# A change to a kernel

A Trainium2 kernel in raw Bass. Each change is traced through the code before it is run; then its result is given, and at the end why.

## The inputs

From the reference program:

~~~python
kernel_name = 'mk_seq_postln_d4_jaxref_r8_2ce64b'
~~~

The reference program's inputs, by name, type and shape:

~~~text
L0_attn_query: float32 [1, 2048, 128]
L0_attn_Wq: float32 [128, 128]
L0_attn_bq: float32 [128]
L0_attn_Wk: float32 [128, 128]
L0_attn_bk: float32 [128]
L0_attn_Wv: float32 [128, 128]
L0_attn_bv: float32 [128]
L0_attn_Wo: float32 [128, 128]
L0_attn_bo: float32 [128]
L0_ffn_router_w: float32 [8, 128]
L0_ffn_router_b: float32 [8]
L0_ffn_w1: float32 [8, 1024, 128]
L0_ffn_b1: float32 [8, 1024]
L0_ffn_w2: float32 [8, 128, 512]
L0_ffn_b2: float32 [8, 128]
L1_attn_Wq: float32 [128, 128]
L1_attn_bq: float32 [128]
L1_attn_Wk: float32 [128, 128]
L1_attn_bk: float32 [128]
L1_attn_Wv: float32 [128, 128]
L1_attn_bv: float32 [128]
L1_attn_Wo: float32 [128, 128]
L1_attn_bo: float32 [128]
L1_attn_decay_param: float32 []
L1_ffn_w1_w: float32 [512, 128]
L1_ffn_w1_s: float32 [512]
L1_ffn_w2_w: float32 [512, 128]
L1_ffn_w2_s: float32 [512]
L1_ffn_h1_w: float32 [512, 512]
L1_ffn_h1_s: float32 [512]
L1_ffn_h2_w: float32 [512, 512]
L1_ffn_h2_s: float32 [512]
L1_ffn_w3_w: float32 [128, 512]
L1_ffn_w3_s: float32 [128]
L2_attn_W_in: float32 [128, 256]
L2_attn_conv_x_w: float32 [4, 1, 128]
L2_attn_conv_x_b: float32 [128]
L2_attn_conv_z_w: float32 [4, 1, 128]
L2_attn_conv_z_b: float32 [128]
L2_attn_W_xdbl: float32 [128, 96]
L2_attn_W_dt: float32 [64, 128]
L2_attn_inv_dt: float32 [128]
L2_attn_D: float32 [128]
L2_attn_W_out: float32 [256, 128]
L2_attn_b_out: float32 [128]
L2_ffn_wqkv: float32 [2, 128, 1536]
L2_ffn_q_scale: float32 [2, 64]
L2_ffn_k_scale: float32 [2, 64]
L2_ffn_wo: float32 [2, 512, 128]
L2_ffn_ln_g: float32 [2, 128]
L2_ffn_ln_b: float32 [2, 128]
L2_ffn_w1: float32 [2, 128, 682]
L2_ffn_b1: float32 [2, 682]
L2_ffn_w2: float32 [2, 341, 128]
L2_ffn_b2: float32 [2, 128]
L3_attn_scaling: float32 [64]
L3_attn_qkv_w: float32 [1536, 128]
L3_attn_qkv_b: float32 [1536]
L3_attn_o_w: float32 [128, 1024]
L3_attn_o_b: float32 [128]
L3_ffn_w1_w: float32 [512, 128]
L3_ffn_w1_s: float32 [512]
L3_ffn_w2_w: float32 [512, 128]
L3_ffn_w2_s: float32 [512]
L3_ffn_h1_w: float32 [512, 512]
L3_ffn_h1_s: float32 [512]
L3_ffn_h2_w: float32 [512, 512]
L3_ffn_h2_s: float32 [512]
L3_ffn_w3_w: float32 [128, 512]
L3_ffn_w3_s: float32 [128]
~~~

## The kernel

This version passes the check below. Parts that the changes do not touch are left out, as marked.

~~~python
from contextlib import ExitStack
import numpy as np
import concourse.bass as bass
from concourse import mybir
F32 = mybir.dt.float32
BF16 = mybir.dt.bfloat16
F16 = mybir.dt.float16
I32 = mybir.dt.int32
U32 = mybir.dt.uint32
ALU = mybir.AluOpType
ACT = mybir.ActivationFunctionType
AX = mybir.AxisListType
T, P, NT, NB = 2048, 128, 16, 4
# ... lines 14 to 38 left out
        self.sem, self.base = sem, base
    def __call__(self, n):
        return self.sem, self.base + n
class Core:
# ... lines 43 to 47 left out
        self.X = sb("X", [P, NT, P])
# ... lines 49 to 61 left out
        self.PS = ctx.enter_context(nc.psum_tensor("PS", [P, 8, 512], F32))
# ... lines 63 to 65 left out
    def counter(self, name, n):
        if name not in self.sems:
            if self.retired:
                self.sems[name], self.raised[name] = self.retired.pop()
            else:
                self.sems[name], self.raised[name] = self.ctx.enter_context(self.nc.semaphore("s_" + name)), 0
        base = self.raised[name]
        self.raised[name] = base + n
        return Signal(self.sems[name], base)
# ... lines 75 to 80 left out
    def cb(self, name, a=0, b=None, p0=0, p1=P):
        o, w = BOFF[name]
        return self.CBB[p0:p1, o + a:o + (w if b is None else b)]
# ... lines 84 to 86 left out
    def bank(self, b, n=512, p0=0, p1=P):
# ... lines 88 to 100 left out
        self.cb, self.x, self.w2, self.cb2, self.cbb, self.wout, self.f1w, self.l2w, self.l3w, self.f3w = (
            k.counter("ld_" + n, 16) for n in names)
# ... lines 103 to 106 left out
        e.dma_start(k.CB[:, 0:c1], A["cb"][:, 0:c1]).then_inc(self.cb.sem, 16)
# ... lines 108 to 112 left out
        e.dma_start(k.CB[:, c1:], A["cb"][:, c1:]).then_inc(self.cb2.sem, 16)
# ... lines 114 to 203 left out
class LayerNorm:
    STEPS = 13
# ... lines 206 to 232 left out
    def dve_scale(self, e, b):
        k, n = self.k, self.group
        b0 = b + 1 - n
        at = self.STEPS * (b0 // n)
# ... lines 237 to 239 left out
        at = rsqrt(k, e, rs, var, 4 * n, b0 * 4, self.step, at + 1)
# ... lines 241 to 260 left out
class L0Attention:
# ... lines 262 to 267 left out
        tiles = lambda ap: ap.rearrange("p (t f) -> p t f", t=NT)
# ... lines 269 to 276 left out
        self.QT, self.CQT = wk(o, 2048), wk(o + 2048, 2048)
# ... lines 278 to 304 left out
        self.at = k.counter("l0_at", 4)
# ... lines 306 to 312 left out
        k, PS = self.k, self.k.PS
# ... lines 314 to 370 left out
        k, PS, c = self.k, self.k.PS, self.k.c
# ... lines 372 to 404 left out
    def dve(self, e):
        k, PS, c = self.k, self.k.PS, self.k.c
        self.xt.dve(e)
        for t in range(NT + 1):
            u = t - 1
            if t < NT:
                bk, sm = (2, 3, 0, 1)[t % 4], self.SM[t % 2]
# ... lines 412 to 445 left out
        for t in range(NT + 1):
            if t < NT:
                nb = self.NUM[t % 3]
                for i in range(2):
                    n, half = 2 * t + i, nb[:, 144 * i:144 * i + 144]
                    e.wait_ge(*self.sine(n + 1))
                    e.scalar_tensor_tensor(out=half, in0=PS[:, 2 + n % 4, 144:288], scalar=c("cos", t, t + 1), in1=half, op0=ALU.mult, op1=ALU.add).then_inc(self.cosine.sem)
            if t:
                u = t - 1
                n2 = self.NUM[u % 3].rearrange("p (b f) -> p b f", b=2)
                den, nv = n2[:, :, 128:144], n2[:, :, 0:128].rearrange("p b (h d) -> p b h d", d=8)
# ... lines 457 to 481 left out
class Experts:
# ... lines 483 to 510 left out
        self.bias = k.counter("moe_biases", 2)
        self.zero = k.counter("moe_gates_zero", 1)
        self.logit = k.counter("moe_logits", 1)
        self.top = k.counter("moe_top", 46)
# ... lines 515 to 534 left out
        for src, o, n in ((W0[:, x * 1024:(x + 1) * 1024], 0, 256), (W0[:, 8192 + x * 512:8192 + (x + 1) * 512], 1024, 128)):
            yield src[:, part * n:(part + 1) * n], slice(o + part * n, o + (part + 1) * n)
    def pe(self, e):
        k, PS = self.k, self.k.PS
# ... lines 539 to 552 left out
        def first(i):
# ... lines 554 to 559 left out
            for half in range(2):
                bk, o = (i % 2, kb * 128) if not half else (2 + i % 3, 512 + kb * 128)
# ... lines 562 to 671 left out
        k, PS, c = self.k, self.k.PS, self.k.c
# ... lines 673 to 706 left out
    def gates(self, e):
        k, PS, c, top = self.k, self.k.PS, self.k.c, self.top
# ... lines 709 to 734 left out
        e.tensor_tensor(G, G, O1, ALU.add).then_inc(top.sem)
        e.wait_ge(*self.zero(1))
        e.wait_ge(*top(41))
        e.tensor_copy(GP[:, :, 0:8], G).then_inc(top.sem)
        e.wait_ge(*top(42))
        e.tensor_tensor(RG, G, GP[:, :, 0:8], ALU.subtract).then_inc(top.sem)
        e.wait_ge(*top(43))
        e.tensor_copy(GP[:, :, 32:40], RG).then_inc(top.sem)
        e.wait_ge(*top(44))
        e.tensor_tensor(RG, RG, GP[:, :, 32:40], ALU.subtract).then_inc(top.sem)
        e.wait_ge(*top(45))
        e.tensor_copy(GP[:, :, 64:72], RG).then_inc(top.sem)
    def pool(self, e):
        self.begin.meet(e)
        e.memset(self.GP, 0.0).then_inc(self.zero.sem)
# ... lines 750 to 755 left out
class DecayAttention:
# ... lines 757 to 762 left out
        tiles = lambda ap: ap.rearrange("p (t f) -> p t f", t=NT)
        self.w = k.W2[:, 520:1032]
        self.QT, self.KT = wk(0, 2048), wk(2048, 2048)
# ... lines 766 to 792 left out
    def pe(self, e):
        k, PS, w = self.k, self.k.PS, self.w
# ... lines 795 to 824 left out
        for b in range(NB + 1):
            if b < NB:
# ... lines 827 to 830 left out
                for j in range(4):
                    s_ = slice((4 * b + j) * 128, (4 * b + j + 1) * 128)
                    i = e.matmul(PS[:, 6 + b % 2, j * 128:(j + 1) * 128], self.KT[:, s_], self.QT[:, s_], start=True, stop=True)
# ... lines 834 to 855 left out
    def act(self, e):
# ... lines 857 to 861 left out
        e.activation(SC[:, 2:3], SC[:, 1:2], ACT.Exp).then_inc(self.dexp.sem)
# ... lines 863 to 865 left out
        e.activation(self.DT, c("expn"), ACT.Exp, scale=la).then_inc(self.dexp.sem)
        e.activation(self.DROW, c("trow"), ACT.Exp, scale=la).then_inc(self.dexp.sem)
        e.activation(SC[:, 6:7], c("scol"), ACT.Exp, scale=la).then_inc(self.dexp.sem)
        e.wait_ge(*self.dec(6))
        e.activation(SC[:, 7:8], SC[:, 9:10], ACT.Exp).then_inc(self.dexp.sem)
        for b in range(NB):
            tb = self.TM[b]
            e.wait_ge(*self.qk(5 * b + self.KNEG))
            e.activation(tb, tb, ACT.Exp).then_inc(self.kexp.sem)
        for p in range(8):
            tb = self.TM[p % 4]
            e.wait_ge(*self.kvs(3 * p + self.KN))
            e.activation(tb[:, 256:512], tb[:, 256:512], ACT.Exp).then_inc(self.kvexp.sem)
        for b in range(NB):
            e.wait_ge(*self.outs(b + 1))
            e.activation(self.OT[:, b * 512:(b + 1) * 512], k.bank(2 + b), ACT.Copy).then_inc(self.ot.sem)
        for b in range(NB):
            self.ln.act(e, b)
    def dve(self, e):
        k, PS, c, SC = self.k, self.k.PS, self.k.c, self.SC
# ... lines 886 to 901 left out
        for b in range(NB):
            s_, tb, at = slice(b * 512, (b + 1) * 512), self.TM[b], 5 * b
            e.wait_ge(*self.proj(2 * b + 1))
            e.tensor_scalar(self.QT[:, s_], k.bank(2 + 2 * b % 4), c("l1bq"), None, ALU.add).then_inc(self.qk.sem)
            if not b:
                e.wait_ge(*self.dexp(4))
            e.wait_ge(*self.qk(at + self.Q))
            e.tensor_tensor(self.QDT[:, s_].rearrange("p (c n) -> p c n", n=128), self.QT[:, s_].rearrange("p (c n) -> p c n", n=128),
                            self.DROW.unsqueeze(1).broadcast_to([P, 4, 128]), ALU.mult).then_inc(self.qk.sem)
            e.wait_ge(*self.proj(2 * b + 2))
            e.tensor_scalar(tb, k.bank(3 + 2 * b % 4), c("l1bk"), 0.0, ALU.add, ALU.min).then_inc(self.qk.sem)
            e.tensor_scalar(self.KT[:, s_], k.bank(3 + 2 * b % 4), c("l1bk"), 0.0, ALU.add, ALU.max).then_inc(self.qk.sem)
            e.wait_ge(*self.kexp(b + 1))
            e.wait_ge(*self.qk(at + self.KPOS))
            e.tensor_tensor(self.KT[:, s_], self.KT[:, s_], tb, ALU.add).then_inc(self.qk.sem)
        two = lambda ap: ap.rearrange("p (t f) -> p t f", t=2)
        bias = c("l1bkv").rearrange("p (s f) -> p s f", s=2)
        for p in range(10):
            if p < 8:
# ... lines 921 to 927 left out
                e.tensor_tensor(two(tb[:, 0:256]), p4[:, :, 0, :], bias[:, 0:1, :].broadcast_to([P, 2, 128]), ALU.add).then_inc(self.kvs.sem)
                e.tensor_tensor(self.V[:, 2 * p:2 * p + 2, :], p4[:, :, 1, :], bias[:, 1:2, :].broadcast_to([P, 2, 128]), ALU.add).then_inc(self.kvs.sem)
# ... lines 930 to 940 left out
            if p >= 2:
# ... lines 942 to 945 left out
                for j in range(2):
                    t = 2 * u + j
                    src = PS[:, u % 2, j * 128:(j + 1) * 128]
                    if t == 0:
                        e.tensor_copy(self.MS[:, 1, :], src).then_inc(self.state.sem)
                    elif t < NT - 1:
                        e.wait_ge(*self.state(t))
                        e.scalar_tensor_tensor(out=self.MS[:, t + 1, :], in0=self.MS[:, t, :], scalar=SC[:, 7:8], in1=src, op0=ALU.mult, op1=ALU.add).then_inc(self.state.sem)
        for b in range(NB):
# ... lines 955 to 957 left out
            e.tensor_tensor(four(self.PT[b % 2]), four(k.bank(6 + b % 2)), self.DT.unsqueeze(1).broadcast_to([P, 4, 128]), ALU.mult).then_inc(self.prob.sem)
# ... lines 959 to 962 left out
    def pool(self, e):
        k = self.k
        self.begin.meet(e)
        e.tensor_tensor(k.X[:, :, :], k.X[:, :, :], k.c("l1bo").unsqueeze(1).broadcast_to([P, NT, P]), ALU.add).then_inc(self.biased.sem)
class Ternary:
# ... lines 968 to 990 left out
    def pe(self, e):
        k, PS = self.k, self.k.PS
# ... lines 993 to 995 left out
        for n in range(32):
            b, ob, half = n // 8, n // 2 % 4, n % 2
            s_, o = slice(b * 512, (b + 1) * 512), half * 512 + ob * 128
# ... lines 999 to 1006 left out
        for n in range(32):
            layer, b, ob = n // 16, n // 4 % 4, n % 4
            s_ = slice(b * 512, (b + 1) * 512)
            wl, src = (self.h1, self.H1) if not layer else (self.h2, self.H2)
# ... lines 1011 to 1017 left out
            for kb in range(4):
                i = e.matmul(k.bank(2 + (n + 2) % 6), wl[:, kb, ob * 128:(ob + 1) * 128], src[:, kb, s_], start=kb == 0, stop=kb == 3)
# ... lines 1020 to 1029 left out
    def act(self, e):
# ... lines 1031 to 1034 left out
        for i in range(4):
            q = slice(i * 256, (i + 1) * 256)
            e.activation(self.WP[0][:, q], self.W[:, q], ACT.Copy).then_inc(self.wh.sem)
        for b in range(NB):
            s_ = slice(b * 512, (b + 1) * 512)
            self.xt.ready(e, b)
            e.activation(self.XP[0][:, s_], k.XT[:, s_], ACT.Copy).then_inc(self.xh.sem)
        for n in range(16):
# ... lines 1043 to 1046 left out
            e.activation(self.S1[n % 3], k.bank(2 + 2 * n % 6), ACT.Silu, scale=c(f + "s1", ob, ob + 1)).then_inc(self.silu.sem)
        for n in range(32):
            layer, b, ob = n // 16, n // 4 % 4, n % 4
            s_ = slice(b * 512, (b + 1) * 512)
            dst, sc = (self.H2, "h1") if not layer else (self.H1, "h2")
            e.wait_ge(*self.mid(n + 1))
            e.activation(dst[:, ob, s_], k.bank(2 + (n + 2) % 6), ACT.Gelu, scale=c(f + sc, ob, ob + 1)).then_inc(self.gelu.sem)
        for b in range(NB):
            self.ln.act(e, b)
    def dve(self, e):
        k, PS, c, f = self.k, self.k.PS, self.k.c, self.f
        self.xt.dve(e)
        self.begin.meet(e)
        for i in range(4):
            q = slice(i * 256, (i + 1) * 256)
            e.wait_ge(*self.wh(i + 1))
            e.tensor_tensor(self.WP[1][:, q], self.W[:, q], self.WP[0][:, q], ALU.subtract).then_inc(self.wl.sem)
        for b in range(NB):
            s_ = slice(b * 512, (b + 1) * 512)
# ... lines 1066 to 1072 left out
        for b in range(NB):
# ... lines 1074 to 1076 left out
            e.tensor_tensor(k.XB[:, :, :], four(PS[:, 2 + (b + 4) % 6, :]), c(f + "s3").unsqueeze(1).broadcast_to([P, 4, P]), ALU.mult).then_inc(self.scaled.sem)
# ... lines 1078 to 1081 left out
class Mamba:
    def __init__(self, k, ld, rows):
# ... lines 1084 to 1103 left out
        self.zero = k.counter("mb_zero", 5)
# ... lines 1105 to 1134 left out
    def pe(self, e):
        k, PS = self.k, self.k.PS
# ... lines 1137 to 1142 left out
        for b in range(NB + 1):
# ... lines 1144 to 1152 left out
            if b:
                u = b - 1
                s_ = slice(u * 512, (u + 1) * 512)
# ... lines 1156 to 1197 left out
        for b in range(NB):
# ... lines 1199 to 1205 left out
            for j in range(4):
                s_ = slice((4 * b + j) * 128, (4 * b + j + 1) * 128)
# ... lines 1208 to 1226 left out
    def rows_b(self, e, n, b):
# ... lines 1228 to 1230 left out
        e.matmul(self.k.bank(i % 2), self.k.cb("selB", n * 128, (n + 1) * 128), self.SPL[:, b * 512:(b + 1) * 512], start=True, stop=True).then_inc(self.selB.sem)
    def rows_c(self, e, n, b):
# ... lines 1233 to 1238 left out
        e.matmul(self.k.bank(2 + i % 2), self.k.cb("selC", n * 128, (n + 1) * 128), self.SPL[:, b * 512:(b + 1) * 512], start=True, stop=True).then_inc(self.selC.sem)
# ... lines 1240 to 1242 left out
    def act(self, e):
        k, c, PS = self.k, self.k.c, self.k.PS
        self.xt.act(e)
        self.begin.meet(e)
        for b in range(NB):
            e.wait_ge(*self.proj(b + 1))
            e.activation(self.PX[:, 1 + b * 512:1 + (b + 1) * 512], k.bank(2 + b), ACT.Copy).then_inc(self.xz.sem)
        n = 4
        for b in range(NB + 2):
            if b < NB:
                s_ = slice(b * 512, (b + 1) * 512)
                e.wait_ge(*self.conv(4 * b + 4))
                e.activation(self.U[:, s_], self.TMP[:, s_], ACT.Silu, bias=c("cxb")).then_inc(self.u.sem)
                e.wait_ge(*self.proj(5 + b))
                e.activation(self.PZ[:, 1 + b * 512:1 + (b + 1) * 512], k.bank(2 + n % 4), ACT.Copy).then_inc(self.xz.sem)
                n += 1
            if 1 <= b < NB + 1:
                u = b - 1
                s_ = slice(u * 512, (u + 1) * 512)
                e.wait_ge(*self.low(2 * u + 1))
                e.activation(self.LOW[0:64, s_], PS[0:64, 2 + n % 4, :], ACT.Copy).then_inc(self.part.sem)
                n += 1
                e.wait_ge(*self.low(2 * u + 2))
                e.activation(self.SPL[0:32, s_], PS[0:32, 2 + n % 4, :], ACT.Copy).then_inc(self.part.sem)
                n += 1
                e.wait_ge(*self.rem(u + 1))
                e.activation(self.SPL[32:64, s_], self.REM[0:32, s_], ACT.Copy).then_inc(self.part.sem)
                e.wait_ge(*self.part(4 * u + self.MD))
                e.activation(self.MID[0:32, s_], self.SPL[32:64, s_], ACT.Copy).then_inc(self.part.sem)
            if b >= 2:
                s_ = slice((b - 2) * 512, (b - 1) * 512)
                e.wait_ge(*self.rem2(b - 1))
                e.activation(self.SPL[64:96, s_], self.REM[0:32, s_], ACT.Copy).then_inc(self.part3.sem)
        e.wait_ge(*self.zero(5))
        for b in range(NB):
            e.wait_ge(*self.dt(b + 1))
            e.activation(self.E1[:, b * 512:(b + 1) * 512], k.bank(2 + b), ACT.Abs, bias=self.inv2).then_inc(self.dabs.sem)
        e.wait_ge(*self.dabs(4))
        e.activation(self.E1, self.E1, ACT.Exp, scale=-1.0).then_inc(self.dexp.sem)
        e.wait_ge(*self.dexp(1))
        for b in range(NB):
            s_ = slice(b * 512, (b + 1) * 512)
            e.activation(self.E2[:, s_], self.E1[:, s_], ACT.Ln, bias=c("ones", 0, 1)).then_inc(self.dln.sem)
# ... lines 1286 to 1294 left out
        e.activation(self.ZS, self.ZS, ACT.Silu, bias=c("czb")).then_inc(self.zs.sem)
        for b in range(NB):
            self.ln.act(e, b)
    def decay_of(self, e, n):
# ... lines 1299 to 1302 left out
        e.activation(self.DA[n % 2], self.DE, ACT.Exp, scale=-float(n + 1)).then_inc(self.decay.sem)
    def copy_c(self, e, n, b):
# ... lines 1305 to 1308 left out
        e.activation(self.CS[i % 4], self.k.bank(2 + i % 2), ACT.Copy).then_inc(self.cs.sem)
    def dve(self, e):
        k, c, PS = self.k, self.k.c, self.k.PS
        self.xt.dve(e)
        self.begin.meet(e)
        for src in (self.PX, self.PZ):
            e.memset(src[:, 0:1], 0.0).then_inc(self.zero.sem)
            e.memset(src[:, 2049:2051], 0.0).then_inc(self.zero.sem)
        e.tensor_scalar(self.inv2, c("invdt"), 2.0, None, ALU.mult).then_inc(self.zero.sem)
        e.wait_ge(*self.zero(4))
        for b in range(NB + 2):
# ... lines 1320 to 1322 left out
            if 1 <= b < NB + 1:
                u = b - 1
                s_ = slice(u * 512, (u + 1) * 512)
# ... lines 1326 to 1328 left out
            if b >= 2:
                u = b - 2
                s_ = slice(u * 512, (u + 1) * 512)
                e.wait_ge(*self.part(4 * u + self.PM))
                e.tensor_tensor(self.REM[0:32, s_], self.REM[0:32, s_], self.MID[0:32, s_], ALU.subtract).then_inc(self.rem2.sem)
        e.wait_ge(*self.zero(5))
# ... lines 1335 to 1339 left out
        for b in range(NB):
            s_ = slice(b * 512, (b + 1) * 512)
# ... lines 1342 to 1364 left out
        for b in range(NB):
            s_ = slice(b * 512, (b + 1) * 512)
# ... lines 1367 to 1371 left out
    def taps(self, e, dst, src, a, n, w, js, done, at):
        c = self.k.c
        for j in js:
            if not j:
                e.tensor_scalar(dst, src[:, a:a + n], c(w, 0, 1), None, ALU.mult).then_inc(done.sem)
            else:
                e.wait_ge(*done(at + j))
                e.scalar_tensor_tensor(out=dst, in0=src[:, a + j:a + j + n], scalar=c(w, j, j + 1), in1=dst, op0=ALU.mult, op1=ALU.add).then_inc(done.sem)
    def scale_in(self, e, n, b):
        i, s_ = 4 * n + b, slice(b * 512, (b + 1) * 512)
# ... lines 1382 to 1385 left out
    def pool(self, e):
# ... lines 1387 to 1390 left out
        e.tensor_tensor(k.X[:, :, :], k.X[:, :, :], k.c("bout").unsqueeze(1).broadcast_to([P, NT, P]), ALU.add).then_inc(self.biased.sem)
        for n in range(16):
            e.wait_ge(*self.scan(n + 1))
            for b in range(NB):
                i, s_ = 4 * n + b, slice(b * 512, (b + 1) * 512)
# ... lines 1396 to 1398 left out
class LocalAttention:
    STEPS = 15
    def __init__(self, k, ld, l):
        self.k, self.ld, self.l, self.begin = k, ld, l, Barrier(k)
        o0 = l * 3114
        self.wqkv = k.W0[:, o0:o0 + 1536]
        self.wo = k.W0[:, o0 + 1536:o0 + 2048].rearrange("p (k f) -> p k f", k=4)
        at = [0]
        def take(n):
            at[0] += n
            return k.wk(at[0] - n, n)
        heads = lambda ap, h: ap.rearrange("p (h n) -> p h n", h=h)
        self.CT = take(2048).rearrange("p (t s d) -> p t s d", t=NT, s=2)
        self.SN = take(2048).rearrange("p (t s d) -> p t s d", t=NT, s=2)
        self.QK = [take(1024) for _ in range(2)]
        self.RO = [take(1024) for _ in range(2)]
# ... lines 1415 to 1421 stand in the diff
        self.SS, self.RS = take(32)[:, 0:16], take(32)[:, 0:16]
# ... lines 1423 to 1429 stand in the diff
        self.vproj = k.counter("la_v_proj", 16)
        self.qk = k.counter("la_qk", 16)
        self.v = k.counter("la_v", 16)
        self.sq = k.counter("la_squares", 16)
        self.step = k.counter("la_norm_steps", 16 * self.STEPS)
# ... lines 1435 to 1441 stand in the diff
        self.rden = k.counter("la_rden", 16)
        self.prob = k.counter("la_probs", 32)
        self.ptr = k.counter("la_probs_turned", 32)
        self.ptr2 = k.counter("la_probs_turned_before", 30)
        self.pt = k.counter("la_probs_copied", 62)
        self.pv = k.counter("la_outputs", 16)
# ... lines 1448 to 1459 stand in the diff
            if i < NT:
                self.pe_project(e, i)
            if 4 <= i < NT + 4:
                self.pe_turn_probs(e, i - 4, 0)
            if i < NT:
                self.pe_values(e, i)
            if 4 <= i < NT + 4:
                self.pe_turn_probs(e, i - 4, 1)
            if 2 <= i < NT + 2:
                self.pe_scores(e, i - 2, 0)
# ... lines 1470 to 1483 left out
    def pe_project(self, e, t):
        k = self.k
        s_ = slice(t * 128, (t + 1) * 128)
# ... lines 1487 to 1494 left out
    def pe_values(self, e, t):
        k = self.k
        if t >= 5:
            e.wait_ge(*self.ott(t - 4))
        elif t >= 2:
            e.wait_ge(*self.v(t - 1))
        e.matmul(k.bank(6 + (t + 1) % 2), k.XT[:, t * 128:(t + 1) * 128], self.wqkv[:, 1024:1536], start=True, stop=True).then_inc(self.vproj.sem)
    def pe_turn_heads(self, e, t):
        k = self.k
        e.wait_ge(*self.rot(t + 1))
# ... lines 1505 to 1511 stand in the diff
    def turned(self, t, hg):
# ... lines 1513 to 1521 stand in the diff
            e.wait_ge(*self.exp(2 * t - 1))
        elif t >= 2:
# ... lines 1524 to 1536 stand in the diff
        px, bk = self.PX[t % 2], 2 + 2 * hg
        e.wait_ge(*self.prob(2 * t + hg + 1))
        if t + 1 + hg >= NT:
            e.wait_ge(*self.pt(self.turned(t - 1, hg)))
# ... lines 1541 to 1547 stand in the diff
        if t:
            for i in range(4):
                m = e.matmul(PS[64:128, bk + 1, i * 64:(i + 1) * 64], px[:, hg * 4 + i, 0:64], k.eye[:, 0:64], start=True, stop=True)
            m.then_inc(self.ptr2.sem)
    def pe_weigh(self, e, i):
        k, PS, t = self.k, self.k.PS, i - 4
        bk, v, before = 6 + i % 2, self.VV[t % 6], self.VV[(t - 1) % 6]
        if i >= 5:
            e.wait_ge(*self.added(i - 4))
        else:
            e.wait_ge(*self.v(4))
        for j in range(4):
            if j % 2 == 0:
                e.wait_ge(*self.pt(self.turned(t, j // 2)))
            for q in range(2):
                h = 2 * j + q
                m = e.matmul(PS[64 * q:64 * q + 64, bk, j * 128:(j + 1) * 128], v[:, h, :], self.PT[:, h, 0:128], start=True, stop=True)
            if t:
                for q in range(2):
                    h = 2 * j + q
                    m = e.matmul(PS[64 * q:64 * q + 64, bk, j * 128:j * 128 + 64], before[:, h, :], self.PT[:, h, 128:192], start=False, stop=True, skip_group_check=True)
        m.then_inc(self.pv.sem)
# ... lines 1570 to 1576 stand in the diff
            if 4 <= i:
                self.act_turn_probs(e, i - 4, 0)
            if i < NT:
                self.act_values(e, i)
            if 4 <= i:
                self.act_turn_probs(e, i - 4, 1)
            if 2 <= i < NT + 2:
                self.act_exp(e, i - 2, 0)
            if 4 <= i:
                self.act_weigh(e, i)
            if i < NT:
# ... lines 1588 to 1592 left out
    def act_project(self, e, t):
# ... lines 1594 to 1597 left out
        e.activation(self.QK[t % 2].rearrange("p (b n) -> p b n", b=2), self.k.PS[:, 0:2, :], ACT.Copy).then_inc(self.qk.sem)
    def act_values(self, e, t):
        if t >= 6:
            e.wait_ge(*self.pv(t - 4))
        e.wait_ge(*self.vproj(t + 1))
        e.activation(self.VV[t % 6], self.k.PS[:, 6 + (t + 1) % 2, :].rearrange("p (h d) -> p h d", h=8), ACT.Copy).then_inc(self.v.sem)
    def act_squares(self, e, t):
        if t >= 2:
            e.wait_ge(*self.turn(t - 1))
        e.wait_ge(*self.qk(t + 1))
        e.activation(self.RO[t % 2], self.QK[t % 2], ACT.Square).then_inc(self.sq.sem)
    def act_turn_heads(self, e, t):
        k = self.k
        if t >= 2:
# ... lines 1612 to 1621 stand in the diff
            e.wait_ge(*self.ptr(2 * (t - 1)))
            if t >= 3:
# ... lines 1624 to 1631 stand in the diff
        if t and not hg:
            e.wait_ge(*self.pv(t))
        e.wait_ge(*self.ptr(2 * t + hg + 1))
        e.activation(self.PT[:, hs, 0:128], k.bank(bk).rearrange("p (h n) -> p h n", h=4), ACT.Copy).then_inc(self.pt.sem)
        if t:
            e.wait_ge(*self.ptr2(2 * (t - 1) + hg + 1))
            e.activation(self.PT[64:128, hs, 128:192], k.PS[64:128, bk + 1, 0:256].rearrange("p (h n) -> p h n", h=4), ACT.Copy).then_inc(self.pt.sem)
    def act_weigh(self, e, i):
        t = i - 4
        if t:
            e.wait_ge(*self.out(t))
        e.wait_ge(*self.pv(t + 1))
        e.activation(self.OTT, self.k.bank(6 + i % 2), ACT.Copy).then_inc(self.ott.sem)
# ... lines 1645 to 1652 stand in the diff
        e.wait_ge(*self.table(8))
        if self.kept:
            e.wait_ge(*self.kept(16))
        for i in range(NT + 5):
            if 5 <= i:
                t = i - 5
                e.wait_ge(*self.out(t + 1))
                e.tensor_tensor(k.X[:, t, :], k.X[:, t, :], k.bank(6 + i % 2, 128), ALU.add).then_inc(self.added.sem)
            if 1 <= i <= NT:
                self.dve_normalise(e, i - 1)
            if 3 <= i < NT + 3:
                den = self.DEN[(i - 3) % 2]
                e.wait_ge(*self.exp(2 * (i - 3) + 2))
                e.reciprocal(den[:, 1, :], den[:, 0, :]).then_inc(self.rden.sem)
# ... lines 1667 to 1675 left out
    def dve_normalise(self, e, t):
        k, qk, ro, step = self.k, self.QK[t % 2], self.RO[t % 2], self.step
        at = self.STEPS * t
        e.wait_ge(*self.sq(t + 1))
        if t:
            e.wait_ge(*step(at))
        e.tensor_reduce(self.SS, ro.rearrange("p (h d) -> p h d", h=16), AX.X, ALU.add).then_inc(step.sem)
        e.wait_ge(*step(at + 1))
        e.tensor_scalar(self.SS, self.SS, 1e-24, None, ALU.max).then_inc(step.sem)
        at = rsqrt(k, e, self.RS, self.SS, 16, 32, step, at + 2)
        q4 = qk.rearrange("p (h d) -> p h d", h=16)
        e.wait_ge(*step(at))
        e.tensor_tensor(q4, q4, self.RS.unsqueeze(2).broadcast_to([P, 16, 64]), ALU.mult).then_inc(step.sem)
        e.wait_ge(*step(at + 1))
        four_ = lambda ap: ap.rearrange("p (s h d) -> p s h d", s=2, h=8)
        e.tensor_tensor(four_(ro), four_(qk), self.CT[:, t, :, :].unsqueeze(2).broadcast_to([P, 2, 8, 64]), ALU.mult).then_inc(step.sem)
    def dve_top(self, e, t, hg):
        lo = 0 if t else 64
        src = self.k.PS[:, 2 * hg:2 * hg + 2, 0:384].rearrange("p b (h n) -> p b h n", h=2)[:, :, :, lo:192]
# ... lines 1695 to 1701 stand in the diff
        tab = k.W1[:, 2560:5632].rearrange("p (s c t d) -> p s c t d", s=2, c=3, t=NT)
        e.wait_ge(*self.ld.l3w(16))
        for s in range(2):
            for hf in range(2):
                a, oh = self.l * 128 + s * 64 + hf * 32, 1 - hf
                scale = k.c("qks", a, a + 32).unsqueeze(1).broadcast_to([P, NT, 32])
                e.tensor_tensor(self.CT[:, :, s, hf * 32:hf * 32 + 32], tab[:, s, 0, :, :], scale, ALU.mult).then_inc(self.table.sem)
                e.tensor_tensor(self.SN[:, :, s, oh * 32:oh * 32 + 32], tab[:, s, 2 if oh == 0 else 1, :, :], scale, ALU.mult).then_inc(self.table.sem)
        e.wait_ge(*self.table(8))
        for i in range(1, NT + 3):
            if i <= NT:
# ... lines 1713 to 1718 left out
                for hf in range(2):
                    e.tensor_tensor(p5[:, :, :, hf, :], q5[:, :, :, 1 - hf, :],
                                    self.SN[:, t, :, hf * 32:hf * 32 + 32].unsqueeze(2).broadcast_to([P, 2, 8, 32]), ALU.mult).then_inc(self.sin.sem)
            if 3 <= i:
                t = i - 3
                px, den, lo = self.PX[t % 2], self.DEN[t % 2], 0 if t else 64
                e.wait_ge(*self.rden(t + 1))
                for hg in range(2):
                    hs = slice(hg * 4, hg * 4 + 4)
                    e.tensor_tensor(px[:, hs, lo:192], px[:, hs, lo:192], den[:, 1, hs].unsqueeze(2).broadcast_to([P, 4, 192 - lo]), ALU.mult).then_inc(self.prob.sem)
class LocalFeedForward:
# ... lines 1730 to 1760 left out
    def pe(self, e):
        k, PS = self.k, self.k.PS
# ... lines 1763 to 1777 left out
        for b in range(NB):
            s_ = slice(b * 512, (b + 1) * 512)
            e.wait_ge(*(self.hodd if b % 2 else self.heven)(b // 2 + 1))
            for kb, (off, w_) in enumerate(BLK3):
# ... lines 1782 to 1784 left out
                e.matmul(k.bank(self.bank_of(2 * n), p1=w_), self.w1[:, HID2 + off:HID2 + off + w_], self.HN[:, s_], start=True, stop=True).then_inc(self.gate.sem)
                if n >= 2:
                    e.wait_ge(*self.gated(n - 1))
                e.matmul(k.bank(self.bank_of(2 * n + 1), p1=w_), self.w1[:, off:off + w_], self.HN[:, s_], start=True, stop=True).then_inc(self.value.sem)
# ... lines 1789 to 1795 left out
    def act(self, e):
# ... lines 1797 to 1803 left out
        for b in (1, 3):
            for j in range(4):
                i = 4 * b + j
                m = e.activation(self.YF[:, b, j, :], k.PS[:, 2 + b, j * 128:(j + 1) * 128], ACT.Identity, scale=rs[:, i:i + 1], bias=off[:, i:i + 1])
            m.then_inc(self.odd.sem)
        for b in (0, 2):
            e.wait_ge(*self.turn(b + 1))
            e.activation(self.HN[:, b * 512:(b + 1) * 512], k.bank(6), ACT.Identity, scale=c("lg", l, l + 1), bias=c("lb", l, l + 1)).then_inc(self.heven.sem)
        for n in range(12):
# ... lines 1813 to 1817 left out
            e.activation(self.GE[n % 3][0:w_, :], k.bank(self.bank_of(2 * n), p1=w_), ACT.Gelu, bias=c("fb1", l * 6 + 3 + kb, l * 6 + 4 + kb, p1=w_)).then_inc(self.gelu.sem)
# ... lines 1819 to 1821 left out
    def dve(self, e):
        k, c, l, nr, PS = self.k, self.k.c, self.l, self.k.NR, self.k.PS
# ... lines 1824 to 1837 left out
        at = rsqrt(k, e, rs, var, 16, 0, self.step, 1)
        e.wait_ge(*self.step(at))
# ... lines 1840 to 1848 left out
        for b in range(NB):
            if b >= 2:
                e.wait_ge(*self.out(b - 1))
            for kb, (off, w_) in enumerate(BLK3):
# ... lines 1853 to 1855 left out
                e.scalar_tensor_tensor(out=self.FH[b % 2][0:w_, kb, :], in0=k.bank(self.bank_of(2 * n + 1), p1=w_), scalar=c("fb1", l * 6 + kb, l * 6 + kb + 1, p1=w_), in1=self.GE[n % 3][0:w_, :], op0=ALU.add, op1=ALU.mult).then_inc(self.gated.sem)
# ... lines 1857 to 1859 left out
            pv = four(PS[:, b % 2, :])
            if self.ln:
                self.ln.dve(e, b, pv)
            else:
                xs = k.X[:, 4 * b:4 * b + 4, :]
                e.tensor_tensor(xs, pv, xs, ALU.add).then_inc(self.added.sem)
    def pool(self, e):
# ... lines 1867 to 1872 left out
        if self.l:
            e.wait_ge(*self.kept(16))
            e.tensor_tensor(k.X[:, :, :], k.X[:, :, :], self.X5.rearrange("p (t f) -> p t f", t=NT), ALU.add).then_inc(self.summed.sem)
            e.wait_ge(*self.summed(1))
        row = k.c("fb2", self.l * 128, (self.l + 1) * 128)
        e.tensor_tensor(k.X[:, :, :], k.X[:, :, :], row.unsqueeze(1).broadcast_to([P, NT, P]), ALU.add).then_inc(self.biased.sem)
class LastConstants:
    def __init__(self, k, ld):
# ... lines 1881 to 1883 left out
        self.scale = self.SC[:, 5:6]
# ... lines 1885 to 1887 left out
    def act(self, e):
        SC = self.SC
        e.wait_ge(*self.onvector(3))
        e.activation(SC[:, 2:3], SC[:, 1:2], ACT.Exp).then_inc(self.onscalar.sem)
# ... lines 1892 to 1899 left out
    def pool(self, e):
        k, SC, done = self.k, self.SC, self.onpool
        heads = lambda ap: ap.rearrange("p (h d) -> p h d", d=64)
        e.wait_ge(*self.ld.l3w(16))
        e.tensor_copy(self.WK2.rearrange("p (h a d) -> p h a d", a=2, d=64), heads(self.wkv[:, 0:256]).unsqueeze(2).broadcast_to([P, 4, 2, 64])).then_inc(done.sem)
# ... lines 1905 to 1910 left out
        e.tensor_scalar(self.scale, SC[:, 4:5], 8.0 * 1.442695041, None, ALU.mult).then_inc(done.sem)
        qb = k.c("qb").rearrange("p (h i) -> p h i", i=2)
        e.wait_ge(*done(4))
        e.tensor_scalar(self.QBS[0:64, 0:8], qb[0:64, :, 0], self.scale[0:64, :], None, ALU.mult).then_inc(done.sem)
        e.wait_ge(*done(5))
        e.tensor_scalar(self.QBS[64:128, 0:8], qb[64:128, :, 1], self.scale[64:128, :], None, ALU.mult).then_inc(done.sem)
class Attention:
# ... lines 1918 to 1923 left out
    def __init__(self, k, ld, const, rows):
# ... lines 1925 to 1928 left out
        heads = lambda ap: ap.bitcast(F16).rearrange("p (g n) -> p g n", g=4)
        pair = lambda ap: ap.rearrange("p (a i n) -> p a i n", a=2, i=2)
        self.KH, self.KL = heads(wk(0, 4096)), heads(wk(4096, 4096))
# ... lines 1932 to 1947 left out
        self.NM = [k.NR[:, 1, 128 + i * 4:132 + i * 4].bitcast(BF16).rearrange("p (t h) -> p t h", h=2) for i in range(2)]
# ... lines 1949 to 1963 left out
        self.top = k.counter("l3_row_max", 32)
        self.row = k.counter("l3_max_rows", 32)
# ... lines 1966 to 1968 left out
        self.pv = k.counter("l3_pv", 512)
# ... lines 1970 to 1973 left out
        self.den = k.counter("l3_denominators", 32)
# ... lines 1975 to 2059 left out
    def pe_max(self, e, ji, u):
# ... lines 2061 to 2064 left out
        q, ts_, ks = self.QH[ji % 3], slice(t * 128, (t + 1) * 128), slice(n * 512, (n + 1) * 512)
# ... lines 2066 to 2073 left out
    def pe_row(self, e, ji):
        k, PS = self.k, self.k.PS
        e.wait_ge(*self.top(ji + 1))
# ... lines 2077 to 2082 left out
        for t in range(4):
            for i in range(2):
                m = e.matmul(PS[64 * i:64 * i + 64, 5, t * 128:(t + 1) * 128], self.NM[ji % 2][:, t, i:i + 1].broadcast_to([P, 64]), k.cb("identb"), start=True, stop=True)
        m.then_inc(self.row.sem)
    def pe_scores(self, e, ji, kt):
        k, g = self.k, self.JOBS[ji][1] // 2
        s_, n = slice(kt * 128, (kt + 1) * 128), 16 * ji + kt
        qh, ql, mx = self.QH[ji % 3], self.QL[ji % 3], self.MX[ji % 2]
        if not kt:
# ... lines 2092 to 2096 left out
        for j, (keys, queries) in enumerate(parts):
            for i in range(2):
                own = slice(64 * i, 64 * i + 64)
                m = e.matmul(k.bank(2 * (kt % 2) + i), keys[own, :], queries[own, :], start=j == 0, stop=j == 3)
        m.then_inc(self.score.sem)
    def pe_weigh(self, e, ji, kt):
        k, g = self.k, self.JOBS[ji][1] // 2
        if ji and not kt:
            e.wait_ge(*self.ou(ji))
        e.wait_ge(*self.exp(16 * ji + kt + 1))
        for i in range(2):
            m = e.matmul(k.PS[64 * i:64 * i + 64, 4, :], self.V[:, kt, g, :], self.PTB[kt // 2 % 2][:, kt % 2, i, :], start=kt == 0, stop=kt == NT - 1)
        m.then_inc(self.pv.sem)
    def pe_sum(self, e, ji):
# ... lines 2111 to 2120 left out
        m.then_inc(self.den.sem)
    def pe_products(self, e, b):
        PS = self.k.PS
# ... lines 2124 to 2130 left out
        PS = self.k.PS
# ... lines 2132 to 2168 left out
    def act_keys(self, e, n):
        k, c, g, b, bk = self.k, self.k.c, n // 4, n % 4, n % 4
        s_ = slice(b * 512, (b + 1) * 512)
        e.wait_ge(*self.kproj(n + 1))
        e.activation(self.KH[:, g, s_], k.bank(bk), ACT.Identity, bias=c("kb", g, g + 1)).then_inc(self.khigh.sem)
    def act_project(self, e, ji):
# ... lines 2175 to 2180 left out
        e.activation(self.QH[ji % 3], k.bank(5), ACT.Identity, scale=self.const.scale, bias=self.const.QBS[:, p:p + 1]).then_inc(self.qhigh.sem)
        e.activation(self.QF[ji % 2], k.bank(5), ACT.Identity, scale=self.const.scale, bias=self.const.QBS[:, p:p + 1]).then_inc(self.qf.sem)
    def act_row(self, e, ji):
# ... lines 2184 to 2186 left out
        e.activation(self.MX[ji % 2], self.k.bank(5), ACT.Copy).then_inc(self.rows.sem)
    def act_exp(self, e, ji, kt):
        n = 16 * ji + kt
        if n >= 4:
            e.wait_ge(*self.pv(n - 3))
            if kt % 2 == 0:
# ... lines 2193 to 2195 left out
        e.activation(self.PTB[kt // 2 % 2][:, kt % 2, :, :], self.k.PS[:, 2 * (kt % 2):2 * (kt % 2) + 2, :], ACT.Exp, scale=1.0 / 64).then_inc(self.exp.sem)
    def act_output(self, e, ji):
        if ji:
            e.wait_ge(*self.ot(ji))
        e.wait_ge(*self.pv(16 * ji + 16))
        e.activation(self.OU, self.k.bank(4), ACT.Copy).then_inc(self.ou.sem)
    def act_denominators(self, e, ji):
        e.wait_ge(*self.den(ji + 1))
        if ji:
            e.wait_ge(*self.dstored(16 * ji))
        e.activation(self.DN, self.k.bank(5), ACT.Copy).then_inc(self.dcopy.sem)
    def sp(self, e):
        for ji in range(31):
# ... lines 2209 to 2219 left out
            for i in range(2):
                e.dma_start(self.RC[64 * i:64 * i + 64, :], self.rdens[i:i + 1, :].broadcast_to([64, 512])).then_inc(self.rwide.sem, 16)
# ... lines 2222 to 2265 left out
    def dve_keys(self, e, n):
        k, g, b, bk = self.k, n // 4, n % 4, n % 4
        e.wait_ge(*self.khigh(n + 1))
        s_ = slice(b * 512, (b + 1) * 512)
        e.scalar_tensor_tensor(out=self.KL[:, g, s_], in0=k.bank(bk), scalar=k.c("kb", g, g + 1), in1=self.KH[:, g, s_], op0=ALU.add, op1=ALU.subtract).then_inc(self.klow.sem)
    def dve_values(self, e, t):
        k, n = self.k, 16 + t
        heads = lambda ap: ap.rearrange("p (g d) -> p g d", g=4)
        e.wait_ge(*self.vproj(t + 1))
        e.tensor_tensor(self.V[:, t, :, :], heads(k.bank(n % 4, 256)), heads(k.c("vb")), ALU.add).then_inc(self.v.sem)
# ... lines 2276 to 2280 left out
    def dve_max(self, e, ji, u):
        if ji >= 32:
            return
        if not u and ji >= 2:
            e.wait_ge(*self.top(ji - 1))
        e.wait_ge(*self.maxs(16 * ji + u + 1))
        e.tensor_reduce(self.PM[ji % 2][:, u // 4, :, u % 4], self.k.PS[:, 6:8, :], AX.X, ALU.max).then_inc(self.maxes.sem)
    def dve_top(self, e, ji):
# ... lines 2289 to 2291 left out
        e.tensor_reduce(self.NM[ji % 2], self.PM[ji % 2], AX.X, ALU.max, negate=True).then_inc(self.top.sem)
    def dve_sum(self, e, ji, g):
# ... lines 2294 to 2296 left out
        if not g and ji >= 2:
            e.wait_ge(*self.den(ji - 1))
# ... lines 2299 to 2314 left out
    def dve_last_invert(self, e):
        e.wait_ge(*self.den(32))
# ... lines 2317 to 2320 left out
    def pool(self, e):
# ... lines 2322 to 2324 left out
        e.tensor_tensor(k.X[:, :, :], k.X[:, :, :], k.c("ob").unsqueeze(1).broadcast_to([P, NT, P]), ALU.add).then_inc(self.biased.sem)
# ... lines 2326 to 2332 left out
    def pool_sum(self, e, ji, g):
# ... lines 2334 to 2336 left out
        if not g and ji >= 2:
            e.wait_ge(*self.den(ji - 1))
# ... lines 2339 to 2355 left out
def program(nc, A, out):
    ctx = ExitStack()
    with ctx:
# ... lines 2359 to 2381 left out
        def _(e):
# ... lines 2383 to 2391 left out
        def _(e):
# ... lines 2393 to 2395 left out
        def _(e):
# ... lines 2397 to 2399 left out
        def _(e):
# ... lines 2401 to 2403 left out
        def _(e):
# ... lines 2405 to 2419 left out
def lay_out(i):
# ... lines 2421 to 2475 left out
    for nm, o in (("selB", 0), ("selC", 16)):
# ... lines 2477 to 2502 left out
    half = np.arange(0, 64, 2, dtype=f)
# ... lines 2504 to 2523 left out
~~~

## The check

Each version is built for the chip and then run in the instruction-level simulator with its race detector on. The run must end, and the outputs must be finite and agree with the reference within bounds. A version can fail by a data race, a semaphore race, a deadlock, NaN or inf, wrong values, a read of memory that it has not written, or a refusal by the build. The simulator fills memory that was never written with NaN and refuses most reads of bytes that still belong to an earlier tile.

## Change 1, to the kernel above

~~~diff
--- before.py
+++ after.py
@@ -1415,7 +1415,7 @@
         self.PB = take(1024)
         self.VV = [heads(take(512), 8) for _ in range(6)]
         self.QT = [heads(take(512), 4) for _ in range(2)]
-        self.KZ = [heads(take(1024), 8) for _ in range(3)]
+        self.KT = take(4 * 576).rearrange("p (j n) -> p j n", j=4)
         self.PX = [heads(take(1536), 8) for _ in range(2)]
         self.PT = heads(take(1536), 8)
         self.OTT = take(512)
@@ -1423,7 +1423,7 @@
         self.NM = [take(8) for _ in range(2)]
         self.DEN = [heads(take(16), 2) for _ in range(2)]
         self.kept = k.counter("x_kept", 16) if l == 0 else None
-        self.zero = k.counter("la_zero", 5)
+        self.zero = k.counter("la_zero", 2)
         self.table = k.counter("la_tables", 8)
         self.xt = ShiftedTranspose(k)
         self.proj = k.counter("la_qk_proj", 16)
@@ -1435,7 +1435,8 @@
         self.sin = k.counter("la_sines", 32)
         self.rot = k.counter("la_rotated", 16)
         self.turn = k.counter("la_heads", 16)
-        self.heads = k.counter("la_heads_copied", 48)
+        self.heads = k.counter("la_heads_copied", 32)
+        self.wrapped = k.counter("la_keys_before_ring", 3)
         self.sim = k.counter("la_scores", 32)
         self.top = k.counter("la_row_max", 32)
         self.exp = k.counter("la_exp", 32)
@@ -1448,12 +1449,11 @@
         self.ott = k.counter("la_outputs_copied", 16)
         self.out = k.counter("la_products", 16)
         self.added = k.counter("la_added", 16)
-    HQ, HK0, HK1 = range(1, 4)
     def pe(self, e):
         self.begin.meet(e)
         self.xt.pe(e)
         e.wait_ge(*self.ld.l2w(16))
-        e.wait_ge(*self.zero(5))
+        e.wait_ge(*self.zero(2))
         for i in range(NT + 5):
             if 5 <= i:
                 self.pe_output(e, i)
@@ -1505,7 +1505,7 @@
         if t >= 3:
             e.wait_ge(*self.pt(self.turned(t - 3, 1)))
         elif t:
-            e.wait_ge(*self.heads(3 * t))
+            e.wait_ge(*self.heads(2 * t))
         for j in range(8):
             m = e.transpose(k.PS[:, 4 + j // 4, (j % 4) * 128:(j % 4 + 1) * 128], self.RO[t % 2][:, j * 128:(j + 1) * 128], k.eye)
         m.then_inc(self.turn.sem)
@@ -1513,9 +1513,11 @@
         return 4 * t + 2 * hg if t else hg + 1
     def pe_scores(self, e, t, hg):
         k, PS = self.k, self.k.PS
-        q, z, before = self.QT[t % 2], self.KZ[t % 3], self.KZ[(t - 1) % 3]
+        q, at = self.QT[t % 2], t % 4 * 128
         lo, bk = 0 if t else 64, 2 * hg
-        e.wait_ge(*self.heads(3 * t + self.HK1))
+        e.wait_ge(*self.heads(2 * t + 2))
+        if t % 4 == 0 and t:
+            e.wait_ge(*self.wrapped(t // 4))
         if not hg and t + 2 < NT:
             e.wait_ge(*self.qk(t + 3))
         elif not hg:
@@ -1524,13 +1526,15 @@
             e.wait_ge(*self.pt(self.turned(t - 2, 0)))
         elif t:
             e.wait_ge(*self.exp(2))
-        for i in range(4):
-            h = hg * 4 + i
-            b_, c0 = bk + i // 2, (i % 2) * 192
-            e.matmul(PS[:, b_, c0 + lo:c0 + 192], k.cb("identb"), k.cb("maskS", lo, 192), start=True, stop=False)
-            if t:
-                e.matmul(PS[:, b_, c0:c0 + 64], q[:, h // 2, :], before[:, h, 64:128], start=False, stop=False)
-            m = e.matmul(PS[:, b_, c0 + 64:c0 + 192], q[:, h // 2, :], z[:, h, :], start=False, stop=True)
+        mask = lambda half: k.cb("maskS", lo, 192, p0=64 * half, p1=64 * half + 64).unsqueeze(1).broadcast_to([64, 2, 192 - lo])
+        for j in range(2):
+            for half in range(2):
+                b_ = bk + (half + j) % 2
+                e.matmul(PS[:, b_, 0:384].rearrange("p (h n) -> p h n", h=2)[:, :, lo:192], k.cb("identb", p0=64 * half, p1=64 * half + 64), mask(half), start=j == 0, stop=False)
+        for j in range(2):
+            for half in range(2):
+                own = slice(64 * half, 64 * half + 64)
+                m = e.matmul(PS[:, bk + half, j * 192 + lo:j * 192 + 192], q[own, 2 * hg + j, :], self.KT[own, 2 * hg + j, at + lo:at + 192], start=False, stop=True)
         m.then_inc(self.sim.sem)
     def pe_turn_probs(self, e, t, hg):
         k, PS = self.k, self.k.PS
@@ -1541,7 +1545,9 @@
         elif not hg:
             e.wait_ge(*self.exp(2 * t + 4))
         else:
-            e.wait_ge(*self.heads(3 * t + 9))
+            e.wait_ge(*self.heads(2 * t + 6))
+            if t % 4 == 1 and t + 3 < NT:
+                e.wait_ge(*self.wrapped(t // 4 + 1))
         for i in range(4):
             m = e.transpose(PS[:, bk, i * 128:(i + 1) * 128], px[:, hg * 4 + i, 64:192], k.eye)
         m.then_inc(self.ptr.sem)
@@ -1570,7 +1576,7 @@
     def act(self, e):
         self.begin.meet(e)
         self.xt.act(e)
-        e.wait_ge(*self.zero(5))
+        e.wait_ge(*self.zero(2))
         for i in range(NT + 4):
             if i < NT:
                 self.act_project(e, i)
@@ -1612,10 +1618,10 @@
             e.wait_ge(*self.sim(2 * (t - 1)))
         e.wait_ge(*self.turn(t + 1))
         e.activation(self.QT[t % 2], k.PS[:, 4, :].rearrange("p (h n) -> p h n", h=4), ACT.Copy).then_inc(self.heads.sem)
-        pv = k.PS[:, 5, :].rearrange("p (h n) -> p h n", h=4)
-        z = self.KZ[t % 3].rearrange("p (h a) n -> p h a n", a=2)
-        e.activation(z[0:64, :, 0, :], pv[0:64, :, :], ACT.Copy).then_inc(self.heads.sem)
-        e.activation(z[64:128, :, 1, :], pv[64:128, :, :], ACT.Copy).then_inc(self.heads.sem)
+        kt = k.PS[:, 5, :].rearrange("p (h n) -> p h n", h=4)
+        e.activation(self.KT[:, :, 64 + t % 4 * 128:192 + t % 4 * 128], kt, ACT.Copy).then_inc(self.heads.sem)
+        if t % 4 == 3 and t + 1 < NT:
+            e.activation(self.KT[:, :, 0:64], kt[:, :, 64:128], ACT.Copy).then_inc(self.wrapped.sem)
     def act_exp(self, e, t, hg):
         nm, px, den, lo = self.NM[t % 2], self.PX[t % 2], self.DEN[t % 2], 0 if t else 64
         if t >= 2 and not hg:
@@ -1624,8 +1630,8 @@
                 e.wait_ge(*self.ptr2(2 * (t - 2)))
         e.wait_ge(*self.top(2 * t + hg + 1))
         for i in range(4):
-            h, c0 = hg * 4 + i, (i % 2) * 192
-            m = e.activation(px[:, h, lo:192], self.k.PS[:, 2 * hg + i // 2, c0 + lo:c0 + 192], ACT.Exp, bias=nm[:, h:h + 1], scale=1.0, accum_out=den[:, 0, h:h + 1])
+            h, c0 = hg * 4 + i, (i // 2) * 192
+            m = e.activation(px[:, h, lo:192], self.k.PS[:, 2 * hg + i % 2, c0 + lo:c0 + 192], ACT.Exp, bias=nm[:, h:h + 1], scale=1.0, accum_out=den[:, 0, h:h + 1])
         m.then_inc(self.exp.sem)
     def act_turn_probs(self, e, t, hg):
         k, hs, bk = self.k, slice(hg * 4, hg * 4 + 4), 2 + 2 * hg
@@ -1645,8 +1651,6 @@
     def dve(self, e):
         k = self.k
         self.begin.meet(e)
-        for z in self.KZ:
-            e.memset(z[:, :, :], 0.0).then_inc(self.zero.sem)
         e.memset(self.PT[0:64, :, 128:192], 0.0).then_inc(self.zero.sem)
         e.memset(k.XT[64:128, 0:1], 0.0).then_inc(self.zero.sem)
         self.xt.dve(e)
@@ -1695,7 +1699,7 @@
         if t >= 2:
             e.wait_ge(*self.exp(2 * (t - 2) + hg + 1))
         e.wait_ge(*self.sim(2 * t + hg + 1))
-        e.tensor_reduce(self.NM[t % 2][:, hg * 4:hg * 4 + 4], src, AX.X, ALU.max, negate=True).then_inc(self.top.sem)
+        e.tensor_reduce(self.NM[t % 2][:, hg * 4:hg * 4 + 4].rearrange("p (h b) -> p b h", b=2), src, AX.X, ALU.max, negate=True).then_inc(self.top.sem)
     def pool(self, e):
         k = self.k
         self.begin.meet(e)
~~~

### Trace

**Step 1, the hunks in order.**
- `KZ` (3 × 1024 columns) becomes `KT`, 4 × 576 columns viewed as `p j n`.
- `la_zero` goes from 5 to 2.
- `la_heads_copied` goes from 48 to 32, and a new counter `wrapped` has size 3. The names HQ, HK0 and HK1 go.
- The PE and ACT start waits become `zero(2)`.
- `pe_turn_heads` waits `heads(2 * t)`, guarding banks 4 and 5.
- `pe_scores` reads a key ring. Masks and scores run on 64-row halves, in banks `bk` and `bk + 1`.
- `pe_turn_probs` hg=1 waits `heads(2 * t + 6)`, sometimes also `wrapped`.
- `act_turn_heads` makes one full key copy plus a wrap copy.
- `act_exp` reads bank `i % 2`, column `(i // 2) * 192`.
- `dve` loses three memsets. `dve_top` writes NM through a permuted view.

**Step 2, do the zero counts match?** The removed loop ran three memsets. Those left are `self.PT[0:64, :, 128:192]` and `k.XT[64:128, 0:1]`, so two increments meet `zero(2)`. `KZ` needed zeros because each head was contracted over 128 rows. The new matmuls contract only `own` rows, so no zero padding is read.

**Step 3, is every KT byte written before it is read?** Tile t is stored at columns 64+128(t%4) to 192+128(t%4).
- t=0: lo=64 and at=0, so 64:192 is read, all of it tile 0.
- t=1: 128:320 is read. 128:192 is tile 0's last 64 keys and 192:320 is tile 1.
- t=3: 384:576 is read, and 576 is the ring's end.
- t=4: 0:192 is read. 0:64 comes from the wrap copy at t=3, `kt[:, :, 64:128]`, the last 64 keys of tile 3. 64:192 is tile 4.
- t=15: 384:576 is read, tile 14's tail in 384:448.

PE waits `heads(2 * t + 2)`, the second copy of tile t. At t=4, 8 and 12 it also waits `wrapped(1)`, `(2)` and `(3)`. The wrap copies run at t=3, 7 and 11, which makes three and equals the counter. ACT is strict FIFO, and each increment is attached to its own copy.

**Step 4, can a key copy overwrite keys still wanted?** Tile t replaces t-4, whose keys are last wanted by scores t-3. Before copying, ACT waits `sim(2 * (t - 1))`, the end of scores t-2. Matmuls complete in program order, so scores t-3 are finished too. For t=4 the wait is `sim(6)`, so scores 0, 1 and 2 are done, and slot 0's tail was last read by scores 1. The wrap at t=7 replaces 0:64, read by scores 4, and `sim(12)` covers scores 5. `QT[t % 2]` was last read by scores t-2, covered by the same wait.

**Step 5, banks 4 and 5 now have one more reader, the wrap copy.** At t=3 it reads bank 5 after the KT copy. The next writer is `pe_turn_probs(1, 1)`, with `heads(8)` and, since 1%4==1, `wrapped(1)`. For t=5 and 9 the waits are `wrapped(2)` and `wrapped(3)`. At t=13 the test `t + 3 < NT` fails, and ACT makes no wrap at tile 15, so none is owed. For t=14 and 15 the branch waits on `pt`, after `turn_probs(13, 1)` had already waited `heads(32)`. In `pe_turn_heads`, t=1 waits `heads(2)` and t=2 waits `heads(4)`. From t=3 it waits `pt(turned(t-3, 1))`, whose producer followed `heads(2 * (t - 3) + 6)`, the copies of tile t-1, and the wrap where there is one.

**Step 6, can these waits lock?** Turn-probs t runs at i=t+4 and needs copies of tile t+2. The exact place of the `pe_turn_heads` and `act_turn_heads` calls is left out. The waits fit a turn of tile i-1: the copies of t+2 then fall at i=t+3. Scores 4 at i=6 need the wrap of tile 3 from i=4. No new wait points forward.

**Step 7, do mask and head layout agree?** For hg=0 the mask matmuls are (half 0, bank 0, start), (half 1, bank 1, start), (half 0, bank 1), (half 1, bank 0). Rows 0:64 of the identity give mask rows 0–63 and zeros below; rows 64:128 give the rest. Each bank gets one of each, so each holds the full mask. The start write comes first and covers every column later used, on all 128 partitions; no later start clears its bits. Width is 2·192=384, or 256 at t=0, below 512.

Scores put head 4hg+2j+half in bank bk+half at column 192j. ACT uses i=2j+half, bank i%2, column (i//2)·192, which agrees. DVE reduces `b h n` to `[b, h]`; `"p (h b) -> p b h"` puts (b, h) at 2h+b, which is again head 2j+half.

**Step 8, are the new operands legal?** `identb` and `maskS` slices start at partition 0 or 64 for both operands, as do `q[own]` and `KT[own]`. The mask's zero step is on the moving side only. `cb` takes `p0` and `p1`. KT copies read PSUM and write SBUF on ACT. NM is an SBUF view of four elements. Space shrinks by 3072-2304=768 columns.

**Step 9, does the group bookkeeping hold?** One start covers 384 columns, and the closing writes come in two 192-column parts, with no `skip_group_check`. By element, each part is opened once and closed once, and hardware flags allow it, since stop has no effect. `pe_weigh` uses the skip where a write follows a stop on the same elements; here the j=1 part has had no stop. Whether the check tracks whole banks is not printed, so a refusal remains possible.

**Step 10, do row halves collide in a bank?** The order contains (half 1, bk+1) followed by (half 0, bk+1), then (half 1, bk) followed by (half 0, bk) of the scores. The Trainium skill's PSUM page says different row tiles must not write one bank × quadrant at the same time, and measured collisions or wrong sums. Its tensor-engine page says matmuls start and complete in program order, but also that different row tiles overlap in time. No semaphore separates these pairs. On silicon this is a real exposure. Whether the check's simulator models concurrency inside the PE queue is not shown. The last two score trips keep each half in its own bank.

**Step 11, weighing.** Ring indices, wraps, waits, head order and mask sums all close. What remains is the row-tile overlap of step 10, first if it is modelled, then the group check of step 9. The riskiest new access is the read of KT 0:64 at t=4, 8 and 12, closed by `e.wait_ge(*self.wrapped(t // 4))`. In an in-order simulation of the PE queue the forecast is a pass, with a bank conflict as the main alternative.

Verdict before the run: it passes the check (chance of passing: 71 in 100).

### Result

The version failed with a data race.

~~~text
PsumBankConflict: PSUM bank conflict (core 0): PE WRITE(PS) and the earlier PE WRITE(PS) both use PSUM bank 1, partitions 0-31, and nothing orders them: the earlier instruction is PE instruction #2162 and engine PE is only synchronized with PE instructions through #2159. PSUM collision: two Tensor Engine matmuls from different row tiles (stationary operands at SBUF partitions 64 and 0, tiling mode 64x128) write the same PSUM bank quadrant (partitions 0-127 and 0-127) without ordering. The PE array runs different row tiles of one tiling mode concurrently; on trn2 this is NRT error 1004 (PSUM_COLLISION) at 4 or more fp32 columns per matmul and silently wrong sums at 1-2 columns.
Prior Instruction I-3593 :  PE Matmult out=[dt.float32@PS_set+576:[[4096, 128], [192, 2], [1, 128]]] in=[dt.bfloat16@CBB_set+348352:[[5440, 64], [0, 2], [1, 128]], dt.bfloat16@CBB_set+348160:[[5440, 64], [1, 128]]] start_tensor_calc=True stop_tensor_calc=False tile_size=(64, 128) tile_position=(64, 0) 
Current Instruction I-3594 :  PE Matmult out=[dt.float32@PS_set+576:[[4096, 128], [192, 2], [1, 128]]] in=[dt.bfloat16@CBB_set+192:[[5440, 64], [0, 2], [1, 128]], dt.bfloat16@CBB_set:[[5440, 64], [1, 128]]] start_tensor_calc=False stop_tensor_calc=False tile_size=(64, 128) tile_position=(0, 0) 
~~~

## Trying a fix

Step 10 found this: `b_ = bk + (half + j) % 2` sends both row halves to one bank. I-3593 (position 64) and I-3594 (position 0) are the masks of PS bank 1, one after the other. Full-row masks are needed; the scores already keep one half per bank.

~~~diff
--- before.py
+++ after.py
@@ -1527,13 +1527,11 @@
         elif t:
             e.wait_ge(*self.exp(2))
-        mask = lambda half: k.cb("maskS", lo, 192, p0=64 * half, p1=64 * half + 64).unsqueeze(1).broadcast_to([64, 2, 192 - lo])
-        for j in range(2):
-            for half in range(2):
-                b_ = bk + (half + j) % 2
-                e.matmul(PS[:, b_, 0:384].rearrange("p (h n) -> p h n", h=2)[:, :, lo:192], k.cb("identb", p0=64 * half, p1=64 * half + 64), mask(half), start=j == 0, stop=False)
+        mask = k.cb("maskS", lo, 192).unsqueeze(1).broadcast_to([P, 2, 192 - lo])
+        for half in range(2):
+            e.matmul(PS[:, bk + half, 0:384].rearrange("p (h n) -> p h n", h=2)[:, :, lo:192], k.cb("identb"), mask, start=True, stop=False)
         for j in range(2):
             for half in range(2):
                 own = slice(64 * half, 64 * half + 64)
-                m = e.matmul(PS[:, bk + half, j * 192 + lo:j * 192 + 192], q[own, 2 * hg + j, :], self.KT[own, 2 * hg + j, at + lo:at + 192], start=False, stop=True)
+                m = e.matmul(PS[:, bk + half, j * 192 + lo:j * 192 + 192], q[own, 2 * hg + j, :], self.KT[own, 2 * hg + j, at + lo:at + 192], start=False, stop=j == 1)
         m.then_inc(self.sim.sem)
     def pe_turn_probs(self, e, t, hg):
~~~

Each bank gets one full-row mask over both heads, then scores from one row tile only, so no two row tiles of one tiling mode share a bank. Sums and increments stay the same. `stop=j == 1` closes each bank's group at its last write, which also suits a check by bank; the old kernel likewise left columns without a stop of their own. Remaining risks are that check, the full-row to half-row change inside a bank, and a hidden fault in the key ring. A pass is expected. Chance of passing: 84 in 100.

The patched version passed the check.

The run confirms that with full-row masks, and scores tied to `bk + half`, the check reports no conflict; the patched version was not run on a chip. The patch cures the fault and adds no wait. It gives up only the split of the masks into row halves. `stop=j == 1` was not tried alone, so neither its need nor the harm of `stop=True` is shown. "Full-row masks are needed" is too strong: a wait between differing row tiles would also order them.

## Why change 1 failed

The deciding rule is on the Trainium skill's PSUM page: different row tiles of one tiling mode may not write one bank × quadrant unordered. Before the change these lines were protected by full 128-row contraction, through `k.cb("identb")` and the zero-padded `z[:, h, :]`. A chip would be harmed: the page gives the collision error as measured. This version itself was not run on a chip.

The trace in hindsight. Step 10 found the exact pair and noted that no semaphore separates it. It then set the finding aside with "Whether the check's simulator models concurrency inside the PE queue is not shown", and step 11 assumed "an in-order simulation of the PE queue". The PSUM page states this case as measured, so in-order completion could not close it.

The list in step 10 was also short. By the same rule, the first mask (half 0, bk) is followed by the fourth (half 1, bk), and the third mask (half 0, bk+1) by the score (half 1, bk+1). Its last sentence holds: both trips of the score loop, four matmuls in all, keep each half in its own bank.

Step 9's possible refusal did not come from the build. The patched version closes with `stop=j == 1`, so whether the earlier stops would be objected to later was not run.

To carry over. When matmuls contract over only part of the array's 128 rows, as the 64-row halves do here, list (row tile, bank) for each instruction in issue order. Treat two different row tiles of one tiling mode writing one bank × quadrant without a wait or an explicit drain between them as a collision, even on the same PE queue.
